# A change to a kernel

A Trainium2 kernel in raw Bass. Each change is traced through the code before it is run; then its result is given, and at the end why.

## The kernel

This version passes the check below. Parts that the changes do not touch are left out, as marked.

~~~python
from contextlib import ExitStack
import numpy as np
import concourse.bass as bass
from concourse import mybir
F32 = mybir.dt.float32
BF16 = mybir.dt.bfloat16
ALU = mybir.AluOpType
ACT = mybir.ActivationFunctionType
AX_X = mybir.AxisListType.X
P = 128
Q_PARTS = (0, 0, 1, 0, 2, 1)
K_PARTS = (0, 1, 0, 2, 0, 1)
# ... lines 13 to 17 left out
B_IDENT, B_DENOM, B_SCORE, B_MAX1, B_EXP1, B_PICK = 0, 128, 256, 384, 512, 640
# ... lines 19 to 36 left out
        for part in range(3):
# ... lines 38 to 42 left out
    def wait_ge(self, sem, value):
        name = sem.name
        if value > self.passed.get(name, 0):
            self.e.wait_ge(sem, value)
            self.passed[name] = value
def semaphores(nc, ctx, stage, names):
    return {n: ctx.enter_context(nc.semaphore(f"{stage}_{n}")) for n in names.split()}
class Net:
    def __init__(self, nc, ctx, B, L, D):
        self.nc, self.B, self.L, self.D = nc, B, L, D
        self.T = L // P
        sb = lambda n, s, d=F32: ctx.enter_context(nc.sbuf_tensor(n, s, d))
        self.x = sb("x", [P, B * self.T, D])
        self.cf = sb("const_f_sb", [P, F_COLS])
        self.cb = sb("const_b_sb", [P, B_COLS], BF16)
# ... lines 58 to 64 left out
        self.ident = self.cf[:, F_IDENT:F_IDENT + P]
        self.ones = self.cf[:, F_ONES:F_ONES + P]
        self.ident_b = self.cb[:, B_IDENT:B_IDENT + P]
    def xb(self, b):
        return self.x[:, b * self.T:(b + 1) * self.T, :]
    def mask(self, at):
# ... lines 71 to 86 left out
H, HD = 16, 16
HALF = 8
GROUP = 4
STACK = 6 * HD
TWO_ONES = float(np.array([0x3F803F80], np.uint32).view(np.float32)[0])
# ... lines 92 to 94 left out
    for pair in range(2):
# ... lines 96 to 101 left out
UNITS = units_of_group()
N_UNITS = len(UNITS)
PAIR_UNITS = N_UNITS // 2
HALF_UNITS = 2 * N_UNITS
WHERE = {(h, ib): (u, off) for u, segs in enumerate(UNITS) for h, ib, off in segs}
ATTEND = ((3,), (2,), (1, 0))
BACK_LAG = 10
TURN_SLOT = 3
S_BUFS, INV_BUFS, PROB_BUFS = 11, 3, 13
M_BUFS = 5
STATS_AT, XN_AT, TURN_AT, SPLIT_AT, GATHER_AT, VALUES_AT, SUFFIX_AT = 0, (1, 2), (2, 3), 4, 14, (15, 16), (17, 18)
GROUP_AT, ROW_AT = (9, 13), 14
def width(segs):
    return max(off + (ib + 1) * P for _, ib, off in segs)
def m_col(h, ib):
    return (h % 2) * 4 + ib
def attended_by(n):
# ... lines 119 to 127 stand in the diff
                     ks[0:rows, s, hh, 0:w], start=(k == 0), stop=mask is None, skip_group_check=True)
        if mask is not None:
# ... lines 130 to 136 stand in the diff
            for h in range(GROUP):
# ... lines 138 to 144 stand in the diff
    order = []
    for n in range(total + HALF_UNITS):
        half, at = divmod(n, HALF_UNITS)
        if n % PAIR_UNITS == TURN_SLOT and 0 < n // PAIR_UNITS <= total // PAIR_UNITS:
            order.append(("maxima", n // PAIR_UNITS - 1))
        for k in range(2):
            if at == GROUP_AT[k] and half:
                order.append(("group", 2 * half - 2 + k))
        if half and half % 2 == 0 and ROW_AT <= at < ROW_AT + 4:
            order.append((("turned", "projected")[(at - ROW_AT) % 2], half // 2 - 1, (at - ROW_AT) // 2))
    return {use: i + 1 for i, use in enumerate(order)}
class AttentionWeights:
    def __init__(self, net, ctx, kind, args):
        self.net, self.kind, self.args = net, kind, args
        sb = lambda n, s: ctx.enter_context(net.nc.sbuf_tensor(f"{kind}_{n}", s, F32))
        D = net.D
# ... lines 161 to 166 left out
        self.sem = ctx.enter_context(net.nc.semaphore(f"{kind}_weights_loaded"))
# ... lines 168 to 192 left out
    net.x_loaded = [ctx.enter_context(nc.semaphore(f"x{b}_loaded")) for b in range(net.B)]
# ... lines 194 to 217 left out
def ratio_prep(b, what):
    order = ["x0", "x1"] + [f"{k}{m}" for m in range(2) for k in ("q", "nq", "k", "nk", "va", "vb")]
    return len(order) * b + order.index(what) + 1
def ratio_attention(net, w):
    nc, B, L, D, T = net.nc, net.B, net.L, net.D, net.T
    halves, total = 2 * B, 2 * B * HALF_UNITS
    post = post_uses(total)
    with ExitStack() as ctx:
        s = semaphores(nc, ctx, "ratio", RATIO_SEMS)
        sb = lambda n, sh, d=F32: ctx.enter_context(nc.sbuf_tensor(f"ratio_{n}", sh, d))
        qs = sb("q_stack", [P, 2, HALF, L], BF16)
        ks = sb("k_stack", [P, 2, HALF, L], BF16)
# ... lines 230 to 233 left out
        values_ones = sb("v_ones", [P, 2, T, HALF, 32])
        prob = sb("prob", [P, PROB_BUFS, L])
        o_group = sb("o_group", [P, 2, L])
        o_tok = sb("o_tok", [P, T, D])
        oT = sb("o_T", [P, 2, L // 2])
        rec = sb("rec_den", [P, T, GROUP])
        mx = sb("max_cols", [P, M_BUFS, 8])
        neg = sb("neg_max", [P, M_BUFS, 8])
        m_rest = sb("m_rest", [P, 2, 8])
        m_parts = sb("m_parts", [P, M_BUFS, 3, 8], BF16)
        mT = sb("m_T", [24, M_BUFS, P], BF16)
# ... lines 245 to 252 left out
        den_bank, dot_banks, exp_banks, o_bank, prep_bank, post_bank = bk[0], bk[1:3], bk[3:5], bk[5], bk[6], bk[7]
        sides = "qk"
        gathered = lambda half: (s[f"gathered{half % 2}"], 16 * 14 * (half // 2 + 1))
        def pe(q):
            e = q.e
            def turn_x(b, pair):
                use = ratio_prep(b, f"x{pair}")
# ... lines 260 to 276 left out
            def values(half, pair):
                b, m = divmod(half, 2)
                q.wait_ge(s["prep_read"], ratio_prep(b, f"v{'ab'[pair]}{m}") - 1)
                for tt in range(2):
                    t = 2 * pair + tt
                    for c in range(2):
                        i = e.matmul(prep_bank[:, tt * P:(tt + 1) * P], xnT[:, c, t * P:(t + 1) * P],
                                     w.w_in[:, c, 2 * D + m * P:2 * D + (m + 1) * P], start=(c == 0), stop=(c == 1))
                i.then_inc(s["prep_filled"])
# ... lines 286 to 289 left out
            def dots(n):
# ... lines 291 to 293 left out
            def shift(n):
# ... lines 295 to 318 left out
            def turn_group(g):
                q.wait_ge(s["o_group"], g + 1)
                q.wait_ge(s["post_read"], post["group", g] - 1)
                for t in range(T):
                    i = e.transpose(post_bank[:, t * P:(t + 1) * P], o_group[:, g % 2, t * P:(t + 1) * P], net.ident)
                i.then_inc(s["post_filled"])
# ... lines 325 to 379 left out
            def exponential(n):
                wd = width(UNITS[n % N_UNITS])
                q.wait_ge(s["shifted"], n + 1)
                if n >= PROB_BUFS:
                    q.wait_ge(s["attended"], attended_by(n - PROB_BUFS))
                e.activation(prob[:, n % PROB_BUFS, 0:wd], exp_banks[n % 2][:, 0:wd], ACT.Exp).then_inc(s["prob"])
# ... lines 386 to 409 left out
            def keep_row(b, pair):
                q.wait_ge(s["post_filled"], post["turned", b, pair])
                e.activation(oT[:, :, :], post_bank[:, :].rearrange("p (c t) -> p c t", c=2), ACT.Copy).then_inc(s["post_read"])
# ... lines 413 to 435 left out
        def dve(q):
# ... lines 437 to 465 left out
            def values(half, pair):
                b, m = divmod(half, 2)
                by_head = lambda a: a.rearrange("p (h d) -> p h d", h=HALF)
                q.wait_ge(w.sem, w.loaded)
                q.wait_ge(s["v_ones"], 1)
                q.wait_ge(s["prep_filled"], ratio_prep(b, f"v{'ab'[pair]}{m}"))
                q.wait_ge(s["attended"], 3 * (2 * half - 2))
                for tt in range(2):
                    i = e.tensor_tensor(values_ones[:, half % 2, 2 * pair + tt, :, 0:HD], by_head(prep_bank[:, tt * P:(tt + 1) * P]),
                                        by_head(w.bias_v[:, m * P:(m + 1) * P]), ALU.add)
                i.then_inc(s["prep_read"])
# ... lines 477 to 496 left out
                    e.tensor_scalar(neg[:, ms, :], mx[:, ms, :], -1.0, None, ALU.mult).then_inc(s["m_neg"])
# ... lines 498 to 501 left out
                    e.tensor_copy(part(0), neg[:, ms, :]).then_inc(s["m_hi"])
                if step == 2:
                    q.wait_ge(s["m_hi"], pair + 1)
                    e.tensor_tensor(m_rest[:, 0, :], neg[:, ms, :], part(0), ALU.subtract).then_inc(s["m_rest0"])
                if step == 3:
                    q.wait_ge(s["m_rest0"], pair + 1)
                    e.tensor_copy(part(1), m_rest[:, 0, :]).then_inc(s["m_mid"])
                if step == 4:
                    q.wait_ge(s["m_mid"], pair + 1)
                    e.tensor_tensor(m_rest[:, 1, :], m_rest[:, 0, :], part(1), ALU.subtract).then_inc(s["m_rest1"])
                if step == 5:
                    q.wait_ge(s["m_rest1"], pair + 1)
                    e.tensor_copy(part(2), m_rest[:, 1, :]).then_inc(s["m_lo"])
# ... lines 515 to 517 left out
                e.tensor_copy(mT[:, pair % M_BUFS, :], post_bank[0:24, 0:P // 2].bitcast(BF16)).then_inc(s["post_read"])
# ... lines 519 to 522 left out
                e.tensor_copy(o_group[:, g % 2, :], o_bank[:, :]).then_inc(s["o_group"])
            def finish_group(g):
# ... lines 525 to 536 left out
            def add_row(b, pair):
                xs = net.x[:, b * T + 2 * pair:b * T + 2 * pair + 2, :]
                q.wait_ge(s["post_filled"], post["projected", b, pair])
                q.wait_ge(s["x_bias"], b + 1)
                e.tensor_tensor(xs, post_bank[:, :].rearrange("p (t d) -> p t d", t=2), xs, ALU.add).then_inc(s["post_read"])
# ... lines 542 to 557 left out
            for n in range(total + HALF_UNITS):
                half, at = divmod(n, HALF_UNITS)
                pair, i = divmod(n, PAIR_UNITS)
                splits = 0 < pair <= total // PAIR_UNITS and i < 2
# ... lines 562 to 583 left out
                g, part = divmod(n - BACK_LAG - N_UNITS, N_UNITS)
# ... lines 585 to 614 left out
        def sp(q):
# ... lines 616 to 629 left out
            def gather(half):
                st, sem = half % 2, gathered(half)[0]
# ... lines 632 to 657 left out
        with nc.Block() as block:
# ... lines 659 to 667 left out
            @block.gpsimd
            def _(e):
                pool(Seq(e))
# ... lines 671 to 709 stand in the diff
                     for c in "qk"]
# ... lines 711 to 717 stand in the diff
            def turn_x(b, pair):
                q.wait_ge(s["xn"], 2 * b + pair + 1)
                q.wait_ge(s["prep_read"], zeroed_prep(b, f"x{pair}") - 1)
                turn_blocks(e, prep_bank, lambda t: xn[:, t % 2, :], pair, net.ident).then_inc(s["prep_filled"])
            def project(half, side):
                b, m = divmod(half, 2)
                q.wait_ge(w.sem, w.loaded)
                q.wait_ge(s["prep_read"], zeroed_prep(b, f"{sides[side]}{m}") - 1)
                e.matmul(prep_bank[:, :], w.w_in[:, side, :], xnT[:, m, :], start=True, stop=True).then_inc(s["prep_filled"])
            def values(half, pair):
                b, m = divmod(half, 2)
                q.wait_ge(s["prep_read"], zeroed_prep(b, f"v{'ab'[pair]}{m}") - 1)
                for tt in range(2):
                    t = 2 * pair + tt
                    i = e.matmul(prep_bank[:, tt * P:(tt + 1) * P], xnT[:, m, t * P:(t + 1) * P], w.w_in[:, 2, :],
                                 start=True, stop=True)
                i.then_inc(s["prep_filled"])
            def suffix_sums(b, pair):
                q.wait_ge(s["v_flat"], 4 * b + 4)
                q.wait_ge(s["prep_read"], zeroed_prep(b, f"s{pair}") - 1)
                for tt in range(2):
                    ib = 2 * pair + tt
                    for jb in range(ib, T):
                        upper = net.cf[:, F_TRI:F_TRI + P] if jb == ib else net.ones
                        i = e.matmul(prep_bank[:, tt * 256:(tt + 1) * 256], upper, v_flat[:, jb, :],
                                     start=(jb == ib), stop=(jb == T - 1))
                i.then_inc(s["prep_filled"])
# ... lines 745 to 779 stand in the diff
                q.wait_ge(s["post_read"], post["turned", b, pair] - 1)
                turn_blocks(e, post_bank, lambda t: o_tok[:, t, :], pair, net.ident).then_inc(s["post_filled"])
            def project_row(b, pair):
                q.wait_ge(s["post_read"], post["projected", b, pair] - 1)
                for tt in range(2):
                    for c in range(2):
                        i = e.matmul(post_bank[:, tt * D:(tt + 1) * D], oT[:, c, tt * P:(tt + 1) * P],
                                     w.w_o[:, c, :], start=(c == 0), stop=(c == 1))
                i.then_inc(s["post_filled"])
            def prepare(half, at):
                b, m = divmod(half, 2)
                if m == 0 and at in TURN_AT:
                    turn_x(b, TURN_AT.index(at))
                if SPLIT_AT <= at < SPLIT_AT + 2:
                    project(half, at - SPLIT_AT)
                if at in VALUES_AT:
                    values(half, VALUES_AT.index(at))
                if m == 1 and at in SUFFIX_AT:
# ... lines 798 to 804 stand in the diff
                if half + 1 < halves:
# ... lines 806 to 824 stand in the diff
                cols = slice(b * T, (b + 1) * T)
                q.wait_ge(s["bn_aggr"], b + 1)
                e.activation(net.rstd[:, cols], net.mean_var[:, cols, 1], ACT.Ln, bias=net.eps_ln[:, :]).then_inc(s["log_var"])
                q.wait_ge(s["log_var"], b + 1)
                e.activation(net.rstd[:, cols], net.rstd[:, cols], ACT.Exp, scale=-0.5).then_inc(s["rstd"])
            def keep_x(b, pair):
                q.wait_ge(s["prep_filled"], zeroed_prep(b, f"x{pair}"))
                e.activation(xnT[:, :, pair * 256:(pair + 1) * 256],
                             prep_bank[:, :].rearrange("p (c t) -> p c t", c=2), ACT.Copy).then_inc(s["prep_read"])
            def split(half, side):
                b, m = divmod(half, 2)
                q.wait_ge(w.sem, w.loaded)
                q.wait_ge(s["prep_filled"], zeroed_prep(b, f"{sides[side]}{m}"))
                q.wait_ge(s[f"parts_{sides[side]}"], 16 * half)
                e.activation(parts[:, side, 0, :], prep_bank[:, :], ACT.Identity, bias=w.bias_qk[:, side:side + 1]).then_inc(s["hi"])
            def keep_suffix(b, pair):
                q.wait_ge(s["prep_filled"], zeroed_prep(b, f"s{pair}"))
                q.wait_ge(s["masked_part"], 4 * (b - 1))
# ... lines 843 to 863 stand in the diff
            def prepare(half, at):
                b, m = divmod(half, 2)
                if m == 0 and at == STATS_AT:
                    root(b)
                if m == 0 and at in TURN_AT:
                    keep_x(b, TURN_AT.index(at))
                if SPLIT_AT <= at < SPLIT_AT + 2:
                    split(half, at - SPLIT_AT)
                if m == 1 and at in SUFFIX_AT:
                    keep_suffix(b, SUFFIX_AT.index(at))
# ... lines 874 to 890 stand in the diff
            e = q.e
            def normal(b, pair):
                q.wait_ge(s["rstd"], b + 1)
                q.wait_ge(s["bn_aggr"], b + 1)
                q.wait_ge(s["prep_filled"], zeroed_prep(b, "x0") if pair else zeroed_prep(b - 1, "x1") if b else 0)
                for tt in range(2):
                    t = b * T + 2 * pair + tt
                    i = e.tensor_scalar(xn[:, tt, :], net.x[:, t, :], net.mean_var[:, t, 0:1],
                                        net.rstd[:, t:t + 1], ALU.subtract, ALU.mult)
# ... lines 900 to 909 left out
            def values(half, pair):
                b, m = divmod(half, 2)
                q.wait_ge(w.sem, w.loaded)
                q.wait_ge(s["v_ones"], 1)
                q.wait_ge(s["prep_filled"], zeroed_prep(b, f"v{'ab'[pair]}{m}"))
                q.wait_ge(s["attended"], 3 * (2 * half - 2))
                q.wait_ge(s["v_flat"], 2 * (half - 2) + pair + 1)
                for tt in range(2):
                    i = e.tensor_tensor(values_ones[:, half % 2, 2 * pair + tt, :, 0:HD], by_head(prep_bank[:, tt * P:(tt + 1) * P]),
                                        by_head(w.bias_v[:, m * P:(m + 1) * P]), ALU.add)
                i.then_inc(s["prep_read"])
# ... lines 921 to 959 stand in the diff
                out = o_tok[:, :, gb * 64:(gb + 1) * 64].rearrange("p t (h d) -> p t h d", h=GROUP)
                sums, cnt = num[:, g % 2, :, :, :], c_cnt[:, g % 2, :, :]
                q.wait_ge(s["post_filled"], post["group", g])
                q.wait_ge(s["masked_part"], g + 1)
                q.wait_ge(s["o_tok"], g)
                e.tensor_tensor(rec[:, :, :], view[:, :, :, HD], cnt, ALU.add).then_inc(s["den_sum"])
                e.tensor_tensor(sums, view[:, :, :, 0:HD], sums, ALU.add).then_inc(s["post_read"])
                q.wait_ge(s["den_sum"], g + 1)
                e.reciprocal(rec[:, :, :], rec[:, :, :]).then_inc(s["rec_den"])
                q.wait_ge(s["rec_den"], g + 1)
                q.wait_ge(s["post_read"], post["group", g])
                if b:
                    q.wait_ge(s["post_filled"], post["turned", b - 1, 1])
                e.tensor_tensor(out, sums, rec[:, :, :].unsqueeze(3).to_broadcast([P, T, GROUP, HD]), ALU.mult).then_inc(s["o_tok"])
            def add_row(b, pair):
                xs = net.x[:, b * T + 2 * pair:b * T + 2 * pair + 2, :]
                q.wait_ge(s["post_filled"], post["projected", b, pair])
                q.wait_ge(s["x_bias"], b + 1)
                e.tensor_tensor(xs, post_bank[:, :].rearrange("p (t d) -> p t d", t=2), xs, ALU.add).then_inc(s["post_read"])
            def prepare(half, at):
                b, m = divmod(half, 2)
                if m == 0 and at == STATS_AT:
                    net.row_stats(q, b, net.stats_in, s["bn_stats"], s["bn_aggr"])
                if m == 0 and at in XN_AT:
                    normal(b, XN_AT.index(at))
                if SPLIT_AT <= at < SPLIT_AT + 2:
# ... lines 986 to 1014 stand in the diff
            e = q.e
            def split(half, side):
                q.wait_ge(s["mid"], 2 * half + side + 1)
                e.tensor_tensor(parts[:, side, 2, :], rest[:, :], parts[:, side, 1, :], ALU.subtract).then_inc(s["lo"])
            def flat_values(half, pair):
                b, m = divmod(half, 2)
                q.wait_ge(s["prep_read"], zeroed_prep(b, f"v{'ab'[pair]}{m}"))
                q.wait_ge(s["prep_filled"], zeroed_prep(b - 1, "s1") if b else 0)
                for tt in range(2):
                    t = 2 * pair + tt
                    i = e.tensor_copy(by_head(v_flat[:, t, m * P:(m + 1) * P]), values_ones[:, half % 2, t, :, 0:HD])
                i.then_inc(s["v_flat"])
            def masked_part(g):
                b, gb = divmod(g, 4)
                q.wait_ge(s["c_masked"], 2 * g + 2)
# ... lines 1030 to 1061 stand in the diff
            e = q.e
            def send_parts(half, side):
                q.wait_ge(s["lo"], 2 * half + side + 1)
                q.wait_ge(s["hi"], 2 * half + side + 1)
                if half >= 2:
                    q.wait_ge(*gathered(half - 2))
# ... lines 1068 to 1094 stand in the diff
                sp(Seq(e))
            @block.scalar
            def _(e):
# ... lines 1098 to 1116 left out
        self.net, self.args = net, args
        sb = lambda n, s: ctx.enter_context(net.nc.sbuf_tensor(f"ternary_{n}", s, F32))
        self.up = sb("w_up_T", [P, 2, F])
        self.down = sb("w_down_T", [P, FC, net.D])
def lowrank_feed_forward(net, args, ternary, zeroed):
    nc, B, L, D, T = net.nc, net.B, net.L, net.D, net.T
    n_slots = B * FC
    PREP_AT = {"xa": 1, "xb": 2, "rank": 3}
    W_FIRST, TURNS = 17, 16
# ... lines 1126 to 1130 left out
    order = [(0, "xa"), (0, "xb"), (0, "rank")]
    for n in range(n_slots):
        b, f = divmod(n, FC)
        for what, at in PREP_AT.items():
# ... lines 1135 to 1141 left out
    prep = {use: i + 1 for i, use in enumerate(order)}
    post = lambda b, pair: 2 * b + pair + 1
    with ExitStack() as ctx:
        sb = lambda n, s, d=F32: ctx.enter_context(nc.sbuf_tensor(n, s, d))
# ... lines 1146 to 1148 left out
        scale = sb("lowrank_x_scale", [P, B * T])
# ... lines 1150 to 1166 left out
        h_banks, prep_bank, post_bank, down_banks = bk[0:2], bk[2], bk[3], bk[4:8]
# ... lines 1168 to 1305 left out
                e.tensor_tensor(xs, post_bank[:, :].rearrange("p (t d) -> p t d", t=2), xs, ALU.add).then_inc(s["post_read"])
# ... lines 1307 to 1326 left out
                e.tensor_tensor(net.xb(b), net.xb(b), b2[:, :].unsqueeze(1).to_broadcast([P, T, D]), ALU.add).then_inc(s["x_bias"])
# ... lines 1328 to 1383 left out
    nc, B, L, D, T = net.nc, net.B, net.L, net.D, net.T
    n_slots = B * FC
    with ExitStack() as ctx:
        sb = lambda n, s, d=F32: ctx.enter_context(nc.sbuf_tensor(f"ternary_{n}", s, d))
        s = semaphores(nc, ctx, "ternary", """std scale rms xn turned xnT up gelu h_squared h_summed down h_rows h_rms
            h_rms_eps h_scale x_added stored""")
        scale = sb("x_scale", [P, B * T])
# ... lines 1391 to 1395 left out
        total = sb("square_sum", [P, 2, L])
        hs = sb("h_scale", [P, 2, T])
        bk = net.banks
        h_banks, prep_bank, post_bank, down_banks = bk[0:2], bk[2], bk[3], bk[4:8]
# ... lines 1400 to 1507 left out
            e.tensor_tensor(scale[:, :], scale[:, :], rms[:, :], ALU.mult).then_inc(s["scale"])
# ... lines 1509 to 1555 left out
def two_layer_kernel(nc, a, out):
    B, L, D = a["L0_attn_x"].shape
    with ExitStack() as ctx:
        net = Net(nc, ctx, B, L, D)
# ... lines 1560 to 1589 left out
~~~

## The check

Each version is built for the chip and then run in the instruction-level simulator with its race detector on. The run must end, and the outputs must be finite and agree with the reference within bounds. A version can fail by a data race, a semaphore race, a deadlock, NaN or inf, wrong values, a read of memory that it has not written, or a refusal by the build. The simulator fills memory that was never written with NaN and refuses most reads of bytes that still belong to an earlier tile.

## Change 1, to the kernel above

~~~diff
--- before.py
+++ after.py
@@ -119,9 +119,9 @@
     g, u = divmod(n, N_UNITS)
     part = max(k for k, blocks in enumerate(ATTEND) for _, ib, _ in UNITS[u] if ib in blocks)
     return 3 * g + part + 1
-def product(e, net, n, bank, qs, ks, rows, mask):
+def product(e, net, n, bank, qs, ks, rows, mask, stacks=2):
     g, u = divmod(n, N_UNITS)
-    s = (g // 2) % 2
+    s = (g // 2) % stacks
     for k, (h, ib, off) in enumerate(UNITS[u]):
         w, hh = (ib + 1) * P, (g % 2) * GROUP + h
         i = e.matmul(bank[:, off:off + w], qs[0:rows, s, hh, ib * P:(ib + 1) * P],
@@ -130,7 +130,7 @@
             i = e.matmul(bank[:, off + w - P:off + w], net.ident_b, net.mask(mask),
                          start=False, stop=True, skip_group_check=True)
     return i
-def attend(e, g, part, o_bank, values_ones, prob):
+def attend(e, g, part, o_bank, values_ones, prob, bufs=PROB_BUFS):
     vs, base = (g // 2) % 2, g * N_UNITS
     for ib in ATTEND[part]:
         for jb in range(ib + 1):
@@ -138,7 +138,7 @@
                 u, off = WHERE[h, ib]
                 i = e.matmul(o_bank[32 * h:32 * h + 32, ib * P:(ib + 1) * P],
                              values_ones[:, vs, jb, (g % 2) * GROUP + h, :],
-                             prob[:, (base + u) % PROB_BUFS, off + jb * P:off + (jb + 1) * P],
+                             prob[:, (base + u) % bufs, off + jb * P:off + (jb + 1) * P],
                              start=(jb == 0), stop=(jb == ib), skip_group_check=True)
     return i
 def post_uses(total):
@@ -671,39 +671,62 @@
             @block.tensor
             def _(e):
                 pe(Seq(e))
+ZEROED_LAG = 16
+FOLD_PROBS = 11
+STACKS, FOLDS, TURNED = 3, 8, 3
+FOLD_ROWS = 3
+F_GATHER_AT = 10
+GROUPS_FROM, ROWS_FROM = ZEROED_LAG + N_UNITS + 5, ZEROED_LAG + 4 * N_UNITS + 7
+def group_at(n, groups):
+    g, at = divmod(n - GROUPS_FROM, N_UNITS)
+    return g if at == 0 and 0 <= g < groups else None
+def row_at(n, rows):
+    b, at = divmod(n - ROWS_FROM, 2 * HALF_UNITS)
+    return (b, at) if at < 4 and 0 <= b < rows else (None, None)
+def fold_uses(total):
+    order = []
+    for n in range(total + 3 * HALF_UNITS):
+        if n % PAIR_UNITS == TURN_SLOT and 0 < n // PAIR_UNITS <= total // PAIR_UNITS:
+            order.append(("maxima", n // PAIR_UNITS - 1))
+        if group_at(n, total // N_UNITS) is not None:
+            order.append(("group", group_at(n, total // N_UNITS)))
+        b, at = row_at(n, total // HALF_UNITS // 2)
+        if b is not None:
+            order.append((("turned", "projected")[at % 2], b, at // 2))
+    return {use: i + 1 for i, use in enumerate(order)}
 ZEROED_SEMS = """bn_stats bn_aggr out_stats out_aggr log_var rstd xn prep_filled prep_read hi mid lo
-    parts_q parts_k gathered0 gathered1 v_ones v_flat dots maxima m_neg c_masked m_hi m_rest0 m_mid m_rest1 m_lo
-    post_filled post_read shifted prob attended o_group masked_part den_sum rec_den o_tok x_bias"""
+    parts_q parts_k gathered0 gathered1 gathered2 v_ones v_flat k_ones dots maxima m_zero m_neg c_masked m_hi m_rest m_mid m_lo
+    m_kept m_folded post_filled post_read shifted prob attended o_group masked_part den_sum rec_den o_tok x_bias"""
 def zeroed_prep(b, what):
     order = ["x0", "x1"] + [f"{k}{m}" for m in range(2) for k in ("q", "k", "va", "vb")] + ["s0", "s1"]
     return len(order) * b + order.index(what) + 1
 def zeroed_attention(net, w):
     nc, B, L, D, T = net.nc, net.B, net.L, net.D, net.T
     halves, total = 2 * B, 2 * B * HALF_UNITS
-    post = post_uses(total)
+    post = fold_uses(total)
     with ExitStack() as ctx:
         s = semaphores(nc, ctx, "zeroed", ZEROED_SEMS)
         sb = lambda n, sh, d=F32: ctx.enter_context(nc.sbuf_tensor(f"zeroed_{n}", sh, d))
-        qs = sb("q_stack", [P, 2, HALF, L], BF16)
-        ks = sb("k_stack", [P, 2, HALF, L], BF16)
+        qs = sb("q_stack", [P, STACKS, HALF, L], BF16)
+        ks = sb("k_stack", [P, STACKS, HALF, L], BF16)
         xnT = sb("xn_T", [P, 2, L])
         xn = sb("xn", [P, 2, D])
         parts = sb("parts", [P, 2, 3, L], BF16)
         rest = sb("rest", [P, L])
         values_ones = sb("v_ones", [P, 2, T, HALF, 32])
-        prob = sb("prob", [P, PROB_BUFS, L])
-        o_group = sb("o_group", [P, 2, L])
+        prob = sb("prob", [P, FOLD_PROBS, L])
+        o_group = sb("o_group", [P, L])
         o_tok = sb("o_tok", [P, T, D])
         oT = sb("o_T", [P, 2, L // 2])
         rec = sb("rec_den", [P, T, GROUP])
-        mx = sb("max_cols", [P, M_BUFS, 8])
-        neg = sb("neg_max", [P, M_BUFS, 8])
-        m_rest = sb("m_rest", [P, 2, 8])
-        m_parts = sb("m_parts", [P, M_BUFS, 3, 8], BF16)
-        mT = sb("m_T", [24, M_BUFS, P], BF16)
+        mx = sb("max_cols", [P, FOLDS, 8])
+        neg = sb("neg_max", [P, FOLDS, 8])
+        m_rest = sb("m_rest", [P, 8])
+        m_parts = sb("m_parts", [P, TURNED, P], BF16)
+        mT = sb("m_T", [8 * FOLD_ROWS, TURNED, P], BF16)
         v_flat = sb("v_flat", [P, T, D])
         suffix = sb("v_suffix", [P, 2, T, D])
-        c_masked = sb("c_masked", [P, M_BUFS, 8])
+        c_masked = sb("c_masked", [P, FOLDS, 8])
         num = sb("numer", [P, 2, T, GROUP, HD])
         c_cnt = sb("c_count", [P, 2, T, GROUP])
         part_dram = [[nc.dram_tensor(f"zeroed_parts_{c}{i}", [3, P, L], BF16, kind="Internal").ap() for i in range(2)]
@@ -711,7 +734,8 @@
         bk = net.banks
         dot_banks, exp_banks, o_bank, prep_bank, post_bank = bk[0:3], bk[3:5], bk[5], bk[6], bk[7]
         sides = "qk"
-        gathered = lambda half: (s[f"gathered{half % 2}"], 16 * 12 * (half // 2 + 1))
+        gathered = lambda half: (s[f"gathered{half % STACKS}"], 16 * 12 * (half // STACKS + 1))
+        folded = lambda pair: 16 * FOLD_ROWS * (pair + 1)
         by_head = lambda a: a.rearrange("p (h d) -> p h d", h=HALF)
         def pe(q):
             e = q.e
@@ -745,35 +769,31 @@
             def dots(n):
                 q.wait_ge(*gathered(n // HALF_UNITS))
                 q.wait_ge(s["maxima"], n - 2)
-                product(e, net, n, dot_banks[n % 3], qs, ks, STACK, B_MAX1).then_inc(s["dots"])
+                product(e, net, n, dot_banks[n % 3], qs, ks, STACK, B_MAX1, STACKS).then_inc(s["dots"])
             def shift(n):
                 g, u = divmod(n, N_UNITS)
-                pair, bank, st = n // PAIR_UNITS, exp_banks[n % 2], (g // 2) % 2
-                q.wait_ge(s["post_read"], post["maxima", pair])
+                pair, bank, st = n // PAIR_UNITS, exp_banks[n % 2], (g // 2) % STACKS
+                q.wait_ge(s["m_folded"], folded(pair))
                 q.wait_ge(s["prob"], n - 1)
                 first = True
                 for h, ib, off in UNITS[u]:
-                    wd, hh, c = (ib + 1) * P, (g % 2) * GROUP + h, m_col(h, ib)
+                    wd, hh = (ib + 1) * P, (g % 2) * GROUP + h
                     for jb in range(ib + 1):
-                        e.matmul(bank[:, off + jb * P:off + (jb + 1) * P], ks[0:STACK, st, hh, jb * P:(jb + 1) * P],
-                                 qs[0:STACK, st, hh, ib * P:(ib + 1) * P], start=first, stop=False, skip_group_check=True)
+                        e.matmul(bank[:, off + jb * P:off + (jb + 1) * P], ks[0:STACK + FOLD_ROWS, st, hh, jb * P:(jb + 1) * P],
+                                 qs[0:STACK + FOLD_ROWS, st, hh, ib * P:(ib + 1) * P], start=first, stop=False, skip_group_check=True)
                         first = False
-                    e.matmul(bank[:, off:off + wd], net.cb[0:24, B_PICK + c * P:B_PICK + (c + 1) * P],
-                             mT[:, pair % M_BUFS, :].unsqueeze(1).to_broadcast([24, ib + 1, P]),
-                             start=False, stop=False, skip_group_check=True)
                     i = e.matmul(bank[:, off + wd - P:off + wd], net.ident_b, net.mask(B_EXP1),
                                  start=False, stop=True, skip_group_check=True)
                 i.then_inc(s["shifted"])
             def turn_maxima(pair):
                 q.wait_ge(s["m_lo"], pair + 1)
                 q.wait_ge(s["post_read"], post["maxima", pair] - 1)
-                e.transpose(post_bank[0:24, 0:P // 2].bitcast(BF16),
-                            m_parts[:, pair % M_BUFS, :, :].rearrange("p r c -> p (r c)"), net.ident_b).then_inc(s["post_filled"])
+                e.transpose(post_bank[:, 0:P // 2].bitcast(BF16), m_parts[:, pair % TURNED, :], net.ident_b).then_inc(s["post_filled"])
             def turn_group(g):
                 q.wait_ge(s["o_group"], g + 1)
                 q.wait_ge(s["post_read"], post["group", g] - 1)
                 for t in range(T):
-                    i = e.transpose(post_bank[:, t * P:(t + 1) * P], o_group[:, g % 2, t * P:(t + 1) * P], net.ident)
+                    i = e.transpose(post_bank[:, t * P:(t + 1) * P], o_group[:, t * P:(t + 1) * P], net.ident)
                 i.then_inc(s["post_filled"])
             def turn_row(b, pair):
                 q.wait_ge(s["o_tok"], 4 * b + 4)
@@ -798,7 +818,7 @@
                     suffix_sums(b, SUFFIX_AT.index(at))
             for at in range(HALF_UNITS):
                 prepare(0, at)
-            for n in range(total + HALF_UNITS):
+            for n in range(total + 3 * HALF_UNITS):
                 half, at = divmod(n, HALF_UNITS)
                 if n < total:
                     dots(n)
@@ -806,19 +826,20 @@
                     prepare(half + 1, at)
                 if n % PAIR_UNITS == TURN_SLOT and 0 < n // PAIR_UNITS <= total // PAIR_UNITS:
                     turn_maxima(n // PAIR_UNITS - 1)
-                if half and at in GROUP_AT:
-                    turn_group(2 * half - 2 + GROUP_AT.index(at))
-                if half and half % 2 == 0 and ROW_AT <= at < ROW_AT + 4:
-                    pair, projected = divmod(at - ROW_AT, 2)
-                    (project_row if projected else turn_row)(half // 2 - 1, pair)
-                if 0 <= n - BACK_LAG < total:
-                    shift(n - BACK_LAG)
-                g, part = divmod(n - BACK_LAG - N_UNITS, N_UNITS)
+                g = group_at(n, total // N_UNITS)
+                if g is not None:
+                    turn_group(g)
+                b, step = row_at(n, B)
+                if b is not None:
+                    (project_row if step % 2 else turn_row)(b, step // 2)
+                if 0 <= n - ZEROED_LAG < total:
+                    shift(n - ZEROED_LAG)
+                g, part = divmod(n - ZEROED_LAG - N_UNITS, N_UNITS)
                 if 0 <= g < total // N_UNITS and part < len(ATTEND):
                     q.wait_ge(s["prob"], (g + 1) * N_UNITS)
                     q.wait_ge(s["prep_read"], zeroed_prep(g // 4, f"vb{g // 2 % 2}"))
                     q.wait_ge(s["o_group"], g)
-                    attend(e, g, part, o_bank, values_ones, prob).then_inc(s["attended"])
+                    attend(e, g, part, o_bank, values_ones, prob, FOLD_PROBS).then_inc(s["attended"])
         def act(q):
             e = q.e
             def root(b):
@@ -843,21 +864,21 @@
                 e.activation(suffix[:, b % 2, 2 * pair:2 * pair + 2, :], prep_bank[:, :].rearrange("p (t d) -> p t d", t=2),
                              ACT.Copy).then_inc(s["prep_read"])
             def masked_weight(pair):
-                ms = pair % M_BUFS
+                ms = pair % FOLDS
                 q.wait_ge(s["m_neg"], pair + 1)
-                q.wait_ge(s["masked_part"], (pair - M_BUFS) // 2 + 1)
+                q.wait_ge(s["masked_part"], (pair - FOLDS) // 2 + 1)
                 e.activation(c_masked[:, ms, :], neg[:, ms, :], ACT.Exp, scale=0.25).then_inc(s["c_masked"])
             def exponential(n):
                 wd = width(UNITS[n % N_UNITS])
                 q.wait_ge(s["shifted"], n + 1)
-                if n >= PROB_BUFS:
-                    q.wait_ge(s["attended"], attended_by(n - PROB_BUFS))
-                e.activation(prob[:, n % PROB_BUFS, 0:wd], exp_banks[n % 2][:, 0:wd], ACT.Exp, scale=0.25).then_inc(s["prob"])
+                if n >= FOLD_PROBS:
+                    q.wait_ge(s["attended"], attended_by(n - FOLD_PROBS))
+                e.activation(prob[:, n % FOLD_PROBS, 0:wd], exp_banks[n % 2][:, 0:wd], ACT.Exp, scale=0.25).then_inc(s["prob"])
             def keep_group(g):
                 q.wait_ge(s["attended"], 3 * g + 3)
-                if g >= 2:
-                    q.wait_ge(s["post_filled"], post["group", g - 2])
-                e.activation(o_group[:, g % 2, :], o_bank[:, :], ACT.Copy).then_inc(s["o_group"])
+                if g:
+                    q.wait_ge(s["post_filled"], post["group", g - 1])
+                e.activation(o_group[:, :], o_bank[:, :], ACT.Copy).then_inc(s["o_group"])
             def keep_row(b, pair):
                 q.wait_ge(s["post_filled"], post["turned", b, pair])
                 e.activation(oT[:, :, :], post_bank[:, :].rearrange("p (c t) -> p c t", c=2), ACT.Copy).then_inc(s["post_read"])
@@ -874,17 +895,18 @@
             e.preload_act_table_set("natural_log_exp_and_others")
             for at in range(HALF_UNITS):
                 prepare(0, at)
-            for n in range(total + HALF_UNITS):
+            for n in range(total + 3 * HALF_UNITS):
                 half, at = divmod(n, HALF_UNITS)
-                if n % PAIR_UNITS == 0 and 0 < n <= total:
+                if n % PAIR_UNITS == 2 and 0 < n // PAIR_UNITS <= total // PAIR_UNITS:
                     masked_weight(n // PAIR_UNITS - 1)
                 if half + 1 < halves:
                     prepare(half + 1, at)
-                if half and half % 2 == 0 and at in (ROW_AT, ROW_AT + 2):
-                    keep_row(half // 2 - 1, (at - ROW_AT) // 2)
-                if 0 <= n - BACK_LAG < total:
-                    exponential(n - BACK_LAG)
-                g, part = divmod(n - BACK_LAG - N_UNITS, N_UNITS)
+                b, step = row_at(n, B)
+                if b is not None and step % 2 == 0:
+                    keep_row(b, step // 2)
+                if 0 <= n - ZEROED_LAG < total:
+                    exponential(n - ZEROED_LAG)
+                g, part = divmod(n - ZEROED_LAG - N_UNITS, N_UNITS)
                 if 0 <= g < total // N_UNITS and part == len(ATTEND) - 1:
                     keep_group(g)
         def dve(q):
@@ -921,39 +943,15 @@
             def maxima(n):
                 pair, bank = n // PAIR_UNITS, dot_banks[n % 3]
                 q.wait_ge(s["dots"], n + 1)
-                q.wait_ge(s["m_neg"], pair - M_BUFS + 1)
+                q.wait_ge(s["m_neg"], pair - FOLDS + 1)
                 for h, ib, off in UNITS[n % N_UNITS]:
                     c = m_col(h, ib)
-                    i = e.tensor_reduce(mx[:, pair % M_BUFS, c:c + 1], bank[:, off:off + (ib + 1) * P], AX_X, ALU.max)
+                    i = e.tensor_reduce(mx[:, pair % FOLDS, c:c + 1], bank[:, off:off + (ib + 1) * P], AX_X, ALU.max)
                 i.then_inc(s["maxima"])
-            def split_maxima(pair, step):
-                ms = pair % M_BUFS
-                part = lambda k: m_parts[:, ms, k, :]
-                if step == 0:
-                    q.wait_ge(s["maxima"], (pair + 1) * PAIR_UNITS)
-                    q.wait_ge(s["c_masked"], pair - M_BUFS + 1)
-                    e.tensor_scalar(neg[:, ms, :], mx[:, ms, :], 0.0, -1.0, ALU.max, ALU.mult).then_inc(s["m_neg"])
-                if step == 1:
-                    q.wait_ge(s["m_neg"], pair + 1)
-                    if pair >= M_BUFS:
-                        q.wait_ge(s["post_filled"], post["maxima", pair - M_BUFS])
-                    e.tensor_copy(part(0), neg[:, ms, :]).then_inc(s["m_hi"])
-                if step == 2:
-                    q.wait_ge(s["m_hi"], pair + 1)
-                    e.tensor_tensor(m_rest[:, 0, :], neg[:, ms, :], part(0), ALU.subtract).then_inc(s["m_rest0"])
-                if step == 3:
-                    q.wait_ge(s["m_rest0"], pair + 1)
-                    e.tensor_copy(part(1), m_rest[:, 0, :]).then_inc(s["m_mid"])
-                if step == 4:
-                    q.wait_ge(s["m_mid"], pair + 1)
-                    e.tensor_tensor(m_rest[:, 1, :], m_rest[:, 0, :], part(1), ALU.subtract).then_inc(s["m_rest1"])
-                if step == 5:
-                    q.wait_ge(s["m_rest1"], pair + 1)
-                    e.tensor_copy(part(2), m_rest[:, 1, :]).then_inc(s["m_lo"])
             def keep_maxima(pair):
                 q.wait_ge(s["post_filled"], post["maxima", pair])
-                q.wait_ge(s["shifted"], (pair + 1 - M_BUFS) * PAIR_UNITS)
-                e.tensor_copy(mT[:, pair % M_BUFS, :], post_bank[0:24, 0:P // 2].bitcast(BF16)).then_inc(s["post_read"])
+                q.wait_ge(s["m_folded"], folded(pair - TURNED))
+                e.tensor_copy(mT[:, pair % TURNED, :], post_bank[0:8 * FOLD_ROWS, 0:P // 2].bitcast(BF16)).then_inc(s["post_read"])
             def finish_group(g):
                 b, gb = divmod(g, 4)
                 view = post_bank[:, :].rearrange("p (t h c) -> p t h c", t=T, h=GROUP)
@@ -986,29 +984,25 @@
                     split(half, at - SPLIT_AT)
                 if at in VALUES_AT:
                     values(half, VALUES_AT.index(at))
+            e.memset(ks[STACK:P, :, :, :].rearrange("p s h t -> p (s h t)").bitcast(F32), TWO_ONES).then_inc(s["k_ones"])
             for at in range(HALF_UNITS):
                 prepare(0, at)
-            for n in range(total + HALF_UNITS):
+            for n in range(total + 3 * HALF_UNITS):
                 half, at = divmod(n, HALF_UNITS)
                 pair, i = divmod(n, PAIR_UNITS)
-                splits = 0 < pair <= total // PAIR_UNITS and i < 2
-                if splits:
-                    split_maxima(pair - 1, 3 * i)
                 if n < total:
                     maxima(n)
-                if splits:
-                    split_maxima(pair - 1, 3 * i + 1)
-                    split_maxima(pair - 1, 3 * i + 2)
                 if half + 1 < halves:
                     prepare(half + 1, at)
                 if i == TURN_SLOT and 0 < pair <= total // PAIR_UNITS:
                     keep_maxima(pair - 1)
-                if half and at in GROUP_AT:
-                    finish_group(2 * half - 2 + GROUP_AT.index(at))
-                if half and half % 2 == 0 and at in (ROW_AT + 1, ROW_AT + 3):
-                    b = half // 2 - 1
-                    add_row(b, (at - ROW_AT) // 2)
-                    if at == ROW_AT + 3:
+                g = group_at(n, total // N_UNITS)
+                if g is not None:
+                    finish_group(g)
+                b, step = row_at(n, B)
+                if b is not None and step % 2:
+                    add_row(b, step // 2)
+                    if step == 3:
                         q.wait_ge(s["post_read"], post["projected", b, 1])
                         net.row_stats(q, b, net.stats_out, s["out_stats"], s["out_aggr"])
         def pool(q):
@@ -1030,32 +1024,55 @@
                 q.wait_ge(s["prep_read"], zeroed_prep(b, "s1"))
                 q.wait_ge(s["o_tok"], g - 1)
                 for k in range(2):
-                    c = c_masked[:, (2 * g + k) % M_BUFS, :].rearrange("p (h t) -> p t h", h=2)
+                    c = c_masked[:, (2 * g + k) % FOLDS, :].rearrange("p (h t) -> p t h", h=2)
                     sums = suffix[:, b % 2, :, gb * 64 + k * 32:gb * 64 + (k + 1) * 32]
                     e.tensor_tensor(num[:, g % 2, :, 2 * k:2 * k + 2, :], sums.rearrange("p t (h d) -> p t h d", h=2),
                                     c.unsqueeze(3).to_broadcast([P, T, 2, HD]), ALU.mult)
                     i = e.tensor_tensor(c_cnt[:, g % 2, :, 2 * k:2 * k + 2], c,
                                         net.cf[:, F_COUNT:F_COUNT + T].unsqueeze(2).to_broadcast([P, T, 2]), ALU.mult)
                 i.then_inc(s["masked_part"])
+            def split_maxima(pair):
+                ms = pair % FOLDS
+                part = lambda k: m_parts[:, pair % TURNED, 8 * k:8 * k + 8]
+                q.wait_ge(s["maxima"], (pair + 1) * PAIR_UNITS)
+                q.wait_ge(s["c_masked"], pair - FOLDS + 1)
+                e.tensor_scalar(neg[:, ms, :], mx[:, ms, :], 0.0, -1.0, ALU.max, ALU.mult).then_inc(s["m_neg"])
+                q.wait_ge(s["m_neg"], pair + 1)
+                if pair >= TURNED:
+                    q.wait_ge(s["post_filled"], post["maxima", pair - TURNED])
+                else:
+                    q.wait_ge(s["m_zero"], 1)
+                e.tensor_copy(part(0), neg[:, ms, :]).then_inc(s["m_hi"])
+                q.wait_ge(s["m_hi"], pair + 1)
+                e.tensor_tensor(m_rest[:, :], neg[:, ms, :], part(0), ALU.subtract).then_inc(s["m_rest"])
+                q.wait_ge(s["m_rest"], pair + 1)
+                e.tensor_copy(part(1), m_rest[:, :]).then_inc(s["m_mid"])
+                q.wait_ge(s["m_mid"], pair + 1)
+                e.tensor_tensor(part(2), m_rest[:, :], part(1), ALU.subtract).then_inc(s["m_lo"])
             def prepare(half, at):
                 if SPLIT_AT <= at < SPLIT_AT + 2:
                     split(half, at - SPLIT_AT)
                 if at in VALUES_AT:
                     flat_values(half, VALUES_AT.index(at))
             e.memset(values_ones[:, :, :, :, HD:32], 1.0).then_inc(s["v_ones"])
+            q.wait_ge(s["v_ones"], 1)
+            e.memset(m_parts[:, :, :], 0.0).then_inc(s["m_zero"])
             for at in range(HALF_UNITS):
                 prepare(0, at)
-            for n in range(total + HALF_UNITS):
+            for n in range(total + 3 * HALF_UNITS):
                 half, at = divmod(n, HALF_UNITS)
+                pair, i = divmod(n, PAIR_UNITS)
+                if i == 1 and 0 < pair <= total // PAIR_UNITS:
+                    split_maxima(pair - 1)
                 if half + 1 < halves:
                     prepare(half + 1, at)
-                if half and half % 2 == 0 and at == ROW_AT:
-                    b = half // 2 - 1
+                b, step = row_at(n, B)
+                if step == 0:
                     q.wait_ge(w.sem, w.loaded)
                     q.wait_ge(s["xn"], 2 * b + 2)
                     e.tensor_tensor(net.xb(b), net.xb(b), w.bias_o[:, :].unsqueeze(1).to_broadcast([P, T, D]),
                                     ALU.add).then_inc(s["x_bias"])
-                g, part = divmod(n - BACK_LAG - N_UNITS, N_UNITS)
+                g, part = divmod(n - ZEROED_LAG - N_UNITS, N_UNITS)
                 if 0 <= g < total // N_UNITS and part == len(ATTEND) - 1:
                     masked_part(g)
         def sp(q):
@@ -1068,27 +1085,39 @@
                 e.dma_start(part_dram[side][half % 2].rearrange("r p t -> p r t"),
                             parts[:, side, :, :]).then_inc(s[f"parts_{sides[side]}"], 16)
             def gather(half):
-                st, sem = half % 2, gathered(half)[0]
+                st, dst, sem = half % 2, half % STACKS, gathered(half)[0]
                 for c in sides:
                     q.wait_ge(s[f"parts_{c}"], 16 * (half + 1))
-                q.wait_ge(s["dots"], (half - 1) * HALF_UNITS)
-                q.wait_ge(s["shifted"], (half - 1) * HALF_UNITS)
+                q.wait_ge(s["dots"], (half + 1 - STACKS) * HALF_UNITS)
+                q.wait_ge(s["shifted"], (half + 1 - STACKS) * HALF_UNITS)
                 for stack, side, order in ((qs, 0, Q_PARTS), (ks, 1, K_PARTS)):
                     for strip, part in enumerate(order):
-                        e.dma_start(stack[strip * HD:(strip + 1) * HD, st, :, :],
+                        e.dma_start(stack[strip * HD:(strip + 1) * HD, dst, :, :],
                                     part_dram[side][st][part].rearrange("(h d) t -> d h t", d=HD)).then_inc(sem, 16)
+            def fold(pair):
+                half, at = divmod(pair, 4)
+                if pair == 0:
+                    q.wait_ge(s["k_ones"], 1)
+                q.wait_ge(s["post_read"], post["maxima", pair])
+                q.wait_ge(s["shifted"], (pair + 1 - 4 * STACKS) * PAIR_UNITS)
+                for k in range(FOLD_ROWS):
+                    e.dma_start(qs[STACK + k:STACK + k + 1, half % STACKS, 2 * at:2 * at + 2, :],
+                                mT[8 * k:8 * k + 8, pair % TURNED, :]).then_inc(s["m_folded"], 16)
             def prepare(half, at):
                 if SPLIT_AT <= at < SPLIT_AT + 2:
                     send_parts(half, at - SPLIT_AT)
             for at in range(HALF_UNITS):
                 prepare(0, at)
             gather(0)
-            for n in range(total):
+            for n in range(total + HALF_UNITS):
                 half, at = divmod(n, HALF_UNITS)
+                pair, i = divmod(n, PAIR_UNITS)
                 if half + 1 < halves:
                     prepare(half + 1, at)
-                    if at == GATHER_AT:
+                    if at == F_GATHER_AT:
                         gather(half + 1)
+                if i == TURN_SLOT and 0 < pair <= total // PAIR_UNITS:
+                    fold(pair - 1)
         with nc.Block() as block:
             @block.sync
             def _(e):
~~~

### Trace

1. The diff, hunk by hunk.
 - `product` gains `stacks`; the `qs`/`ks` slot becomes `(g // 2) % stacks`. `attend` gains `bufs` for the `prob` slot.
 - New constants: `ZEROED_LAG` 16, `FOLD_PROBS` 11, `STACKS` 3, `FOLDS` 8, `TURNED` 3. A new post bank order comes from `fold_uses`, `group_at` and `row_at`.
 - Semaphores: `gathered2`, `k_ones`, `m_zero`, `m_rest`, `m_folded` and an unused `m_kept`.
 - Tiles: `qs`/`ks` get three slots, `prob` 11, `o_group` one; `m_parts` becomes `[P, 3, P]` and `mT` `[24, 3, P]`.
 - PE: the pick matmul goes; `shift` contracts 99 rows; `turn_maxima` writes 128 partitions; lag and row placement move.
 - ACT: `masked_weight`, `exponential`, `keep_group` and the loop are re-timed.
 - DVE: `split_maxima` leaves, a memset of `ks[96:128]` arrives, and the loop is re-timed.
 - Pool: gains `split_maxima` and a memset of `m_parts`.
 - SP: `gather` goes to three slots at 10; the new `fold` copies `mT` into `qs` rows 96 to 98.

2. Slots of `product`, `gather` and `shift`. `gather(half)` writes `half % 3`; `dots` and `shift` read `(g // 2) % 3`, and g // 2 is the half. Reuse: `gather(3)` waits for `dots` and `shifted` of (3 + 1 - 3) = 1 half, so slot 0 is finished. Its semaphore `gathered0` was awaited in full by the dots of half 0. This closes.

3. Bias rows. Does 99-row contraction meet unwritten bytes? `ks[STACK:P]` is set to ones with `TWO_ONES` as fp32, before `k_ones`; `fold(0)` waits for `k_ones`, and `shift` waits for `m_folded`, so the ones precede the read. `qs` rows 96 to 98 come from `fold`, one per k, for the pair's two heads. Source column c is `(h % 2) * 4 + ib`; eight rows of 128 flow into two heads of 512, so row c lands at head c // 4, block c % 4. Both sides hold 1024 elements. The values agree.

4. The transpose and `mT`. `m_parts` is zeroed whole before `m_zero`, and the first three splits wait for it, so 128 columns are defined. The bf16 output fills `post_bank[:, 0:64]` viewed as 128 bf16 columns with unit step, which the Trainium skill says lands each element in place. `keep_maxima` reads 24 rows. Closed.

5. Pool operands. `split_maxima` reads `mx`, `neg`, `m_rest` and `m_parts`, all SBUF; no PSUM is touched. Each dependent operation waits for the previous one's semaphore. `c_masked` slots: `masked_weight(8)` waits for `masked_part` 1, which Pool issues at n = 28, ahead of `split_maxima(8)`. Closed.

6. `prob` with 11 slots. With N = `N_UNITS`, the tiles are 128 to 512 columns; four heads need 4 * 1280 columns, ten banks of 512 if packed fully. `units_of_group` is partly left out, so later sums keep N symbolic where possible. With N = 10, `exponential(11)` waits for the attend of unit 0, issued at PE trip 26. At trip 28 PE's `shift(12)` needs `prob` 11, that is units 0 to 10, and not unit 11. No cycle there.

7. `o_group` with one slot: `keep_group(g)` waits for the post fill of group g - 1, and `turn_group(g - 1)` stands at 31 + 10(g - 1) = 21 + 10g on PE, before the attend end at 28 + 10g. Closed.

8. `m_folded`. `folded(pair)` is 48 * (pair + 1). `turn_maxima(1)` stands at PE trip 13, before `shift(0)` at trip 16, so `fold(1)` may be in flight beside `fold(0)`. Can the wait for 48 be met by two increments of fold 0 and one of fold 1? Nothing printed makes SP wait for `fold(0)` to land before `fold(1)`. The Trainium skill's DMA page warns that two DMAs in flight on one semaphore can fill each other's count. This stands as a possible semaphore race; whether the detector names it depends on completion overlap.

9. The longer lag against waits that did not change. DVE `values(half, pair)` still has `q.wait_ge(s["attended"], 3 * (2 * half - 2))`, since `values_ones` has two halves. When does PE issue that last attend? It belongs to group 2*half - 3, part 2. The loop gives n = `ZEROED_LAG` + N + N(2*half - 3) + 2 = 2N*half - 2N + 18. The values of `half` are prepared during half - 1, at n = 2N(half - 1) + 15 and + 16. So the attend comes at offset 18 of that same half, and the values at 15 and 16. With the old lag of 10 the offset was 12, before both. The comparison does not depend on N.

10. Does PE reach offset 18 while DVE waits at 15? For half = 2 and N = 10: DVE trip 35 runs `maxima(35)`, then `prepare(2, 15)`, and `values(2, 0)` waits for `attended` >= 6. PE at trip 35 fills the bank with `values(2, 0)`. At trip 36, `dots(36)` needs `maxima` 34, which is met. Then `prepare(2, 16)` calls PE `values(2, 1)`, with `q.wait_ge(s["prep_read"], zeroed_prep(b, f"v{'ab'[pair]}{m}") - 1)`: the read of `va0` for b = 1. Only DVE `values(2, 0)` gives that increment, after its `attended` wait.

11. What is `attended` by then? Group 0 gives 3 by trip 28. Group 1 part 0 is at n = 36, and stands after `prepare` in the PE trip, so it is not issued; parts 1 and 2 are at 37 and 38. `attended` stays at 3. DVE waits for 6, PE waits for DVE, and both queues are in program order. No other printed line increments `attended` in this stage. The cycle is closed.

12. Does half 2 exist? `halves` is 2 * B, so it needs B >= 2. B comes from the input shape, which is left out; the per-batch code such as `if b`, `suffix[:, b % 2]` and three `STACKS` makes sense only with more than one batch.

13. Remaining places. The post order agrees: maxima, group, row in `fold_uses`, in PE and in the readers; at n = 63 a maxima turn precedes the row. The last row ends at 66 + 40(B - 1), inside total + 60. `qs` and `ks` grow by 16 KiB together, offset partly by `prob` and `o_group`; the total cannot be formed.

14. Ranking. The PE and DVE cycle occurs on every schedule once a third half exists: DVE's `attended` wait sits three trips before its source, and PE's `prep_read` wait two trips before it. The shared `m_folded` semaphore is a possible fault, dependent on overlap. The forecast is that the run stops with PE and DVE waiting on each other.

Verdict before the run: it deadlocks (chance of passing: 4 in 100).

### Result

The version failed with a semaphore race.

~~~text
SemaphoreRace: SP (I-31013) increments semaphore 221:zeroed_m_folded from 48 to 64 and is not ordered after PE (I-40762)'s wait for it >= 48, which can be met by SP (I-30995) (incremented it to 16), SP (I-30996) (incremented it to 32), SP (I-30997) (incremented it to 48) and also by SP (I-30996) (incremented it to 32), SP (I-30997) (incremented it to 48) and this update: on hardware the wait may pass after either.
~~~

## Trying a fix

Step 8 found it: PE's wait for 48 on `zeroed_m_folded` can count two increments of `fold(0)` plus `fold(1)`'s, the message's 48 to 64. `fold` must await its predecessor. Steps 9 to 11 hold too if B >= 2: `ZEROED_LAG` 13 brings the attend to offset 15.

~~~diff
--- before.py
+++ after.py
@@ -672,5 +672,5 @@
             def _(e):
                 pe(Seq(e))
-ZEROED_LAG = 16
+ZEROED_LAG = 13
 FOLD_PROBS = 11
 STACKS, FOLDS, TURNED = 3, 8, 3
@@ -1097,4 +1097,5 @@
             def fold(pair):
                 half, at = divmod(pair, 4)
+                q.wait_ge(s["m_folded"], folded(pair - 1))
                 if pair == 0:
                     q.wait_ge(s["k_ones"], 1)
~~~

SP issues each fold only after the previous 48 increments, so every uncounted increment follows the counted ones; SP waits only on its own copies. With N = 10, PE's last attend and DVE's first `values` share offset 15, and PE attends before its next `prep_read` wait. A group turn now shares a trip with a maxima turn, in the same order everywhere. A fault in left-out lines or another hidden race remains the risk; no space is added. Chance of passing: 79 in 100.

The patched version passed the check.

The run confirms that the two edits together pass; it was not made on a chip. The new SP wait cures the race and gives up the overlap of successive folds on the queue. `ZEROED_LAG` 13 gives up three trips of the longer lag. No run tested it alone, and the shape that fixes B is not shown, so the need for it rests on steps 9 to 11. The unused name `m_kept` stays.

## Why change 1 failed

The rule that decides is one of order: an increment that a wait did not count is safe when it is ordered after the wait, or after the increments that the wait counted. In the failing version `fold(1)` has neither against PE's wait for `fold(0)`: its only effective wait, on `post_read`, follows the copy of its own maxima into `mT`, which needs neither the landing of `fold(0)` nor PE's wait for it. Before the change there was no fold: PE waited on `post_read`, which rises by one per use of a bank that PE refills only after the previous read.

A chip could be harmed: the Trainium skill's DMA page says that DMAs in flight on one semaphore can fill each other's count, and that HWDGE writes the increments of unused engines at once. PE could then read unlanded rows 96 to 98 of `qs`.

The trace in hindsight. Step 8 found the exact mechanism, then left it as "a possible semaphore race; whether the detector names it depends on completion overlap". That was assumed. The check asks for order, and `fold(1)` has no wait on `fold(0)` or `shift(0)`, which is visible on any schedule.

Step 14 then ranked by "occurs on every schedule" and ignored time: the race meets `shift(0)` at PE trip 16, the cycle stands at trips 35 and 36. The earlier fault should have come first.

The cycle of steps 9 to 11 recounts correctly, but it needs a third half and neither run showed it. In the patched version the sixth attend of PE falls at trip 35, after that trip's `values(2, 0)` and before the wait of trip 36, so the cycle is absent.

To carry over. When a change lets successive DMA batches count on one semaphore and a consumer waits for each batch's count, check that something orders each batch's issue after the consumer's wait for the batch before, or after that batch has landed; without either, rank the semaphore race as certain, and compare the trip at which each suspected fault is met.
